# A change to a kernel

A Trainium2 kernel in raw Bass. Each change is traced through the code before it is run; then its result is given, and at the end why.

## The inputs

The reference program's inputs, by name, type and shape:

~~~text
x: float32 [1250, 512]
src: int32 [41250]
dst: int32 [41250]
edge_weight: float32 [41250]
L0_gnn_W_gcn: float32 [512, 128]
L0_gnn_b_gcn: float32 [128]
L0_gnn_W_fc: float32 [512, 128]
L0_gnn_b_fc: float32 [512]
L0_ffn_Wr: float32 [512, 8]
L0_ffn_W1: float32 [8, 512, 256]
L0_ffn_W2: float32 [8, 256, 512]
~~~

## The kernel

This version passes the check below. Parts that the changes do not touch are left out, as marked.

~~~python
from contextlib import ExitStack
import numpy as np
import concourse.bass as bass
from concourse import mybir
ALU = mybir.AluOpType
ACT = mybir.ActivationFunctionType
AX = mybir.AxisListType
F32 = mybir.dt.float32
F16 = mybir.dt.float16
BF16 = mybir.dt.bfloat16
I32 = mybir.dt.int32
P = 128
NODES, DIM, HID = 1250, 512, 128
EDGES = 41250
EXPERTS, FFN = 8, 256
EPS = 1e-5
KD = DIM // P
KF = FFN // P
TILES = -(-NODES // P)
LAST_ROWS = NODES - (TILES - 1) * P
PAD_NODES = TILES * P
GROUP = 16
GROUPS = 7
CHUNKS = 3
CT = GROUP * GROUPS
SPAN = P // GROUP
KEYS = TILES * SPAN
assert CT * CHUNKS * P >= EDGES and CT <= P
FULL_TILES = EDGES // P
REST = EDGES - FULL_TILES * P
LAST_FULL = FULL_TILES - 2 * CT
STEP = GROUP * P * NODES // EDGES
SLACK = 28
CHUNK_STEP = STEP * GROUPS
WINDOW = (GROUPS - 1) * STEP + P
assert WINDOW <= 512
HCOLS = (CHUNKS - 1) * CHUNK_STEP + WINDOW
X_PARTS = [(0, 3), (3, 6), (6, TILES)]
NODE_TILES = [(0, 3), (3, 3), (6, 4)]
for _c, (_a, _n) in enumerate(NODE_TILES[:-1]):
    assert (_a + _n) * P <= (_c + 1) * CHUNK_STEP - SLACK
def schedule():
    ready, begun, order = [], [], []
    for g in range(CHUNKS * GROUPS + 1):
        if g and g % GROUPS == 0:
            a, n = NODE_TILES[g // GROUPS - 1]
            ready += list(range(a, a + n))
        order.append((g, advance(ready, begun)))
    while ready or begun:
        order.append((None, advance(ready, begun)))
    return order
NODE_STEPS = 4
def advance(ready, begun):
    nodes = [tuple(item) for item in begun]
    for item in list(begun):
        item[1] += 1
        if item[1] == NODE_STEPS:
            begun.remove(item)
    if ready:
        nodes.append((ready[0], 0))
        begun.append([ready.pop(0), 1])
    return nodes
SCHEDULE = schedule()
WS = 256.0
QUAD = 4
BATCH = 8
PAIRS = BATCH // 2
TOP = 2
SLOT_TILES = (TOP * NODES + EXPERTS * (P - 1)) // P
SLOTS = SLOT_TILES * P
BIG = float(1 << 20)
C_ID = 0
C_IOTA = C_ID + P
C_REP = C_IOTA + P
C_MASK = C_REP + P
C_START = C_MASK + GROUPS
C_DL = C_START + CHUNKS
C_LT = C_DL + 1
C_TRI = C_LT + EXPERTS * EXPERTS
C_VALID = C_TRI + P
C_M = C_VALID + TILES
C_TOKEN = C_M + SLOT_TILES * EXPERTS
NCONST = C_TOKEN + TILES
def constants():
# ... lines 85 to 87 left out
    c[:, C_IOTA:C_IOTA + P] = p[None, :]
    c[:CT, C_REP:C_REP + P] = (p[:CT, None] % GROUP) == (p[None, :] // SPAN)
    c[:CT, C_MASK:C_MASK + GROUPS] = (p[:CT, None] // GROUP) == np.arange(GROUPS)[None, :]
    c[:CT, C_START:C_START + CHUNKS] = (p[:CT, None] // GROUP) * STEP + np.arange(CHUNKS)[None, :] * CHUNK_STEP - SLACK
    c[:, C_DL] = p % SPAN
    i = np.arange(EXPERTS)
    c[:, C_LT:C_LT + 64] = (i[None, :] < i[:, None]).astype(np.float32).reshape(1, 64)
# ... lines 95 to 100 left out
def gnn_moe_kernel(nc, x, src, dst, ew, w_gcn, b_gcn, w_fc, b_fc, w_r, w1, w2, const, out):
    ctx = ExitStack()
    with ctx:
        def sb(name, shape, dt=F32):
            return ctx.enter_context(nc.sbuf_tensor(name, shape, dt))
        def sem(name):
            return ctx.enter_context(nc.semaphore(name))
        cst = sb("cst", [P, NCONST])
        xs = sb("xs", [P, TILES, DIM])
        src_i = sb("src_i", [CT, CHUNKS, P], I32)
        dst_i = sb("dst_i", [CT, CHUNKS, P], I32)
        w_row = sb("w_row", [CT, CHUNKS, P])
        ROW_KEY, ROW_LO, ROW_W = range(3)
        rows = sb("rows", [CT, 3, CHUNKS, P])
# ... lines 115 to 118 left out
        bad_row = sb("bad_row", [1, 2])
        flag = sb("flag", [1, 1], I32)
        B_KEY, B_LO, B_W = 0, 1, 2
        edge_b = sb("edge_b", [P, 5, CHUNKS * CT], BF16)
        w_rem = sb("w_rem", [P, 2, CT])
        dval = sb("dval", [P, CHUNKS * GROUPS])
        iota_b = sb("iota_b", [P, P, 2], BF16)
        one_src = sb("one_src", [P, 2, PAIRS, P, 2], BF16)
        one_key = sb("one_key", [P, PAIRS, KEYS, 2], BF16)
        key_w = sb("key_w", [P, 2, 3, PAIRS, KEYS, 2], BF16)
        adj = sb("adj", [P, 2, TILES, GROUP * SPAN])
        part_h = sb("part_h", [P, HID])
        one_dst = sb("one_dst", [P, 2, P])
        hT = sb("hT", [P, HCOLS])
        wg = sb("wg", [P, KD, HID])
        wfc = sb("wfc", [P, KD, HID])
        wfcT = sb("wfcT", [P, DIM])
        bg = sb("bg", [P, 1])
        bfc = sb("bfc", [1, DIM])
        wr = sb("wr", [P, KD, EXPERTS])
        xg = sb("xg", [P, TILES, HID])
        stats = sb("stats", [P, TILES, 6])
# ... lines 141 to 143 left out
        nmr = sb("nmr", [P, TILES])
        xn = sb("xn", [P, TILES, DIM])
        xT = sb("xT", [P, 2, KD, P])
        ones = sb("ones", [1, P])
        stage = sb("stage", [P, 2, KD * FFN])
        w1_h = sb("w1_h", [P, EXPERTS, 2, KD, FFN], F16)
        w2_h = sb("w2_h", [P, EXPERTS, 2, KF, DIM], F16)
# ... lines 151 to 164 left out
        before = sb("before", [P, EXPERTS, EXPERTS])
        first = sb("first", [P, EXPERTS])
        first_slot = sb("first_slot", [P, EXPERTS])
        after = sb("after", [P, EXPERTS])
# ... lines 169 to 174 left out
        expert_f = sb("expert_f", [1, SLOT_TILES])
        expert_i = sb("expert_i", [1, SLOT_TILES], I32)
        place = sb("place", [P, 2, TOP, TILES], I32)
        place_b = sb("place_b", [P, 2, TOP, TILES], BF16)
        one_row = sb("one_row", [P, TOP, TILES // 2, P, 2], BF16)
        one_tile = sb("one_tile", [P, TOP, TILES, SLOT_TILES], BF16)
        node_at = sb("node_at", [P, TOP, TILES, SLOT_TILES], F16)
        tile_b = sb("tile_b", [P, SLOT_TILES], BF16)
        node_i = sb("node_i", [P, SLOT_TILES], I32)
        SB = 3
        xt_in = sb("xt_in", [P, SB, DIM])
# ... lines 186 to 190 left out
        def edge_scratch(i, dt=F32):
            v = spare[0:CT, i * CHUNKS * P:(i + 1) * CHUNKS * P]
            return (v if dt == F32 else v.bitcast(dt)).rearrange("p (c e) -> p c e", c=CHUNKS)
        lo_i, hi_i = edge_scratch(0, I32), edge_scratch(1, I32)
        dl, rel, clip, ok_span, ok_win = (edge_scratch(i) for i in range(2, 7))
        YB = TILES // TOP
# ... lines 197 to 201 left out
        bank = [ctx.enter_context(nc.psum_tensor(f"bank{i}", [P, 512], F32)) for i in range(8)]
        ADJ = bank[0:2]
        AGG = bank[2]
        FC, TURN, LOGIT, POS, HT = bank[3], bank[4], bank[5], bank[6], bank[7]
        XT, HPRE, Y = bank[0:2], bank[2:4], bank[4:6]
        s_const, s_edges, s_w = sem("const_in"), sem("edges_in"), sem("w_in")
        s_x = [sem(f"x_in{i}") for i in range(3)]
        s_out = [sem("out_done0"), sem("out_done1")]
        s_pad = sem("pads_cleared")
        s_stage = [sem("stage_in0"), sem("stage_in1")]
        s_split = sem("expert_weights_split")
        s_scaled = sem("expert_weights_scaled")
        s_whi = sem("expert_weights_high")
# ... lines 215 to 218 left out
        s_edgesc = sem("edge_scalars_ready")
# ... lines 220 to 225 left out
        s_xn = sem("normalised_ready")
        s_xnT = sem("normalised_transposed")
        s_xT = sem("transposed_copied")
        s_xT2 = sem("second_transposed_copied")
        s_xn2 = sem("second_normalised_ready")
        s_xg_ps = sem("xg_product")
        s_xg = sem("xg_ready")
        s_wfcT_ps = sem("wfc_transposed")
        s_wfcT = sem("wfc_ready")
        s_bfc_ps = sem("bfc_broadcast")
        s_xb = sem("x_plus_bias")
        s_okey = sem("key_one_hots_ready")
        s_one = sem("one_hots_ready")
        s_adj_ps = sem("adjacency_product")
        s_adj = sem("adjacency_copied")
# ... lines 241 to 243 left out
        s_comb = sem("window_product")
        s_hT = sem("aggregate_added")
# ... lines 246 to 281 left out
        def carve(rows_, n):
            cut[0] += n
            return spare[0:rows_, cut[0] - n:cut[0]]
# ... lines 285 to 290 left out
        x_rows = nc.dram_tensor("x_rows", [PAD_NODES, DIM], F32, kind="Internal").ap()
        y_slots = nc.dram_tensor("y_slots", [SLOTS, DIM], F32, kind="Internal").ap()
        block = ctx.enter_context(nc.Block())
        def edge_view(a, t0, n):
            return a[t0 * P:(t0 + n) * P].rearrange("(t e) -> t e", e=P)
        EDGE_DMAS = 3 * (CHUNKS + 1)
        W_DMAS = 5
        @block.sync
        def _(sp):
            def load_x(i, a, b):
                sp.dma_start(xs[:, a:b, :], x[a * P:b * P, :].rearrange("(t p) d -> p t d", p=P)).then_inc(s_x[i], 16)
            load_x(0, *X_PARTS[0])
            sp.wait_ge(s_pad, 1)
            for a, t in ((src, src_i), (dst, dst_i), (ew, w_row)):
                for c in range(CHUNKS):
                    n = CT if c < CHUNKS - 1 else LAST_FULL
                    sp.dma_start(t[0:n, c, :], edge_view(a, c * CT, n)).then_inc(s_edges, 16)
                sp.dma_start(t[LAST_FULL:LAST_FULL + 1, CHUNKS - 1, 0:REST],
                             a[FULL_TILES * P:EDGES].rearrange("(t e) -> t e", t=1)).then_inc(s_edges, 16)
            sp.dma_start(cst[:, :], const[:, :]).then_inc(s_const, 16)
            load_x(1, *X_PARTS[1])
            sp.wait_ge(s_pad, 2)
            load_x(2, X_PARTS[2][0], TILES - 1)
            sp.dma_start(xs[0:LAST_ROWS, TILES - 1, :], x[(TILES - 1) * P:NODES, :]).then_inc(s_x[2], 16)
            sp.dma_start(wg[:, :, :], w_gcn.rearrange("(k p) h -> p k h", p=P)).then_inc(s_w, 16)
            sp.dma_start(wfc[:, :, :], w_fc.rearrange("(k p) h -> p k h", p=P)).then_inc(s_w, 16)
            sp.dma_start(bg[:, :], b_gcn.rearrange("(p a) -> p a", a=1)).then_inc(s_w, 16)
            sp.dma_start(bfc[:, :], b_fc.rearrange("(a n) -> a n", a=1)).then_inc(s_w, 16)
            sp.dma_start(wr[:, :, :], w_r.rearrange("(k p) e -> p k e", p=P)).then_inc(s_w, 16)
            for n in range(2 * EXPERTS):
                e = n // 2
                if n >= 2:
                    sp.wait_ge(s_split, n - 1)
                w = w1[e].rearrange("(k p) f -> p k f", p=P) if n % 2 == 0 else w2[e].rearrange("(k p) d -> p k d", p=P)
                sp.dma_start(stage[:, n % 2, :].rearrange("p (k f) -> p k f", k=KD if n % 2 == 0 else KF), w)\
                  .then_inc(s_stage[n % 2], 16)
            for t in range(TILES):
                sp.wait_ge(s_xn2, t + 1)
                sp.dma_start(x_rows[t * P:(t + 1) * P, :], xn[:, t, :]).then_inc(s_rowout, 16)
            for m in range(SLOT_TILES):
                sp.wait_ge(s_ysb, m + 1)
                sp.dma_start(y_slots[m * P:(m + 1) * P, :], y_sb[:, m % SB, :]).then_inc(s_yout[m % SB], 16)
            for t in range(TILES):
                sp.wait_ge(s_res, t + 1)
                r = P if t < TILES - 1 else LAST_ROWS
                sp.dma_start(out[t * P:t * P + r, :], res[0:r, t % 2, :]).then_inc(s_out[t % 2], 16)
            for i in range(2):
                sp.wait_ge(s_out[i], 16 * (TILES // 2))
        @block.gpsimd
        def _(pool):
            for t in (src_i, dst_i):
                pool.memset(t[96:CT, CHUNKS - 1, :], 0)
            pool.memset(w_row[96:CT, CHUNKS - 1, :], 0.0).then_inc(s_pad, 1)
            pool.memset(xs[96:P, TILES - 1, :], 0.0).then_inc(s_pad, 1)
            for n in range(2 * EXPERTS):
                pool.wait_ge(s_whi, n + 1)
                dest = (w1_h if n % 2 == 0 else w2_h)[:, n // 2, :, :, :].rearrange("p s k f -> p s (k f)")
                pool.tensor_tensor(dest[:, 1, :], stage[:, n % 2, :], dest[:, 0, :], ALU.subtract).then_inc(s_split, 1)
            pool.wait_ge(s_rowout, 16 * TILES)
            pool.wait_ge(s_node, 1)
            for m in range(SLOT_TILES):
                if m >= SB:
                    pool.wait_ge(s_turn, m - SB + 1)
                pool.indirect_dma_start(out=xt_in[:, m % SB, :], out_offset=None, in_=x_rows[:, :],
                                        in_offset=bass.IndirectOffsetOnAxis(ap=node_i[:, m:m + 1], axis=0))\
                    .then_inc(s_xin[m % SB], 16)
            for i in range(SB):
                pool.wait_ge(s_yout[i], 16 * len(range(i, SLOT_TILES, SB)))
            for t in range(TILES):
                r = P if t < TILES - 1 else LAST_ROWS
                if t >= YB:
                    pool.wait_ge(s_res, t - YB + 1)
                for a in range(TOP):
                    pool.indirect_dma_start(out=y_in[0:r, t % YB, a, :], out_offset=None, in_=y_slots[:, :],
                                            in_offset=bass.IndirectOffsetOnAxis(ap=slot_i[0:r, a, t:t + 1], axis=0))\
                        .then_inc(s_yin[t % YB], 16)
        @block.scalar
        def _(act):
            def split_high(n):
                act.wait_ge(s_stage[n % 2], 16 * (n // 2 + 1))
                act.activation(stage[:, n % 2, :], stage[:, n % 2, :], ACT.Copy, scale=WS).then_inc(s_scaled, 1)
                act.wait_ge(s_scaled, n + 1)
                dest = (w1_h if n % 2 == 0 else w2_h)[:, n // 2, :, :, :].rearrange("p s k f -> p s (k f)")
                act.activation(dest[:, 0, :], stage[:, n % 2, :], ACT.Copy).then_inc(s_whi, 1)
            def copy_xg(t):
                act.wait_ge(s_xg_ps, t + 1)
                act.activation(xg[:, t, :], bank[2 + t % 2][:, 0:HID], ACT.Copy).then_inc(s_xg, 1)
            for i, (a, b) in enumerate(X_PARTS):
                act.wait_ge(s_mv, i + 1)
                act.activation(std[:, a:b], mv[:, a:b, 1], ACT.Sqrt).then_inc(s_std, 1)
                act.wait_ge(s_rstd, i + 1)
                for t in range(a, b):
                    act.activation(xn[:, t, :], xs[:, t, :], ACT.Identity, bias=nmr[:, t:t + 1],
                                   scale=rstd[:, t:t + 1]).then_inc(s_xn, 1)
                    if t >= 3:
                        copy_xg(t - 3)
            for t in range(TILES - 3, TILES):
                copy_xg(t)
            def edge_group(g):
                for i in range(GROUP // QUAD):
                    if i == GROUP // QUAD // 2 and g:
                        copy_agg(g - 1)
                    act.wait_ge(s_adj_ps, g * (GROUP // QUAD) + i + 1)
                    o = adj[:, g % 2, :, QUAD * i * SPAN:QUAD * (i + 1) * SPAN].rearrange("p b (t s) -> p t b s", t=QUAD)
                    act.activation(o, ADJ[i % 2][:, 0:QUAD * KEYS].rearrange("p (t b s) -> p t b s", t=QUAD, s=SPAN),
                                   ACT.Copy).then_inc(s_adj, 1)
            def copy_agg(g):
                act.wait_ge(s_agg_ps, g + 1)
                act.activation(part_h[:, :], AGG[:, 0:HID], ACT.Copy).then_inc(s_agg, 1)
            def node_step(t, k):
                if k == 0:
                    act.wait_ge(s_mv, 3 + t + 1)
                    act.activation(std[:, t:t + 1], mv[:, t, 1:2], ACT.Sqrt).then_inc(s_std, 1)
                if k == 1:
                    act.wait_ge(s_rstd, 3 + t + 1)
                    act.activation(xn[:, t, :], xs[:, t, :], ACT.Identity, bias=nmr[:, t:t + 1],
                                   scale=rstd[:, t:t + 1]).then_inc(s_xn2, 1)
                if k == 2:
                    act.wait_ge(s_xnT, TILES + t + 1)
                    if t >= 2:
                        act.wait_ge(s_lg_ps, t - 1)
                    act.activation(xT[:, t % 2, :, :], TURN[:, :].rearrange("p (k n) -> p k n", k=KD), ACT.Copy)\
                       .then_inc(s_xT2, 1)
            for g, nodes in SCHEDULE:
                if g is not None and g < CHUNKS * GROUPS:
                    edge_group(g)
                    if g < 2 * EXPERTS:
                        split_high(g)
                elif g is not None:
                    copy_agg(g - 1)
                for t, k in nodes:
                    node_step(t, k)
            act.wait_ge(s_sub, 1)
            act.activation(pr[:, :, :], lg[:, :, :], ACT.Exp).then_inc(s_exp, 1)
            def turned_high(m):
                act.wait_ge(s_turn, m + 1)
                if m >= SB:
                    act.wait_ge(s_h, m - SB + 1)
                act.activation(xT_h[:, m % SB, 0, :, :], XT[m % 2][:, :].rearrange("p (k n) -> p k n", k=KD),
                               ACT.Copy).then_inc(s_xh, 1)
            def gelu(m):
                act.wait_ge(s_h, m + 1)
                if m >= SB:
                    act.wait_ge(s_hl, m - SB + 1)
                    act.wait_ge(s_hh, m - SB + 1)
                act.activation(hid[:, m % SB, :, :], HPRE[m % 2][:, 0:KF * P].rearrange("p (k n) -> p k n", k=KF),
                               ACT.Gelu, scale=1.0 / WS).then_inc(s_gelu, 1)
            def copy_y(m):
                act.wait_ge(s_y, m + 1)
                if m >= SB:
                    act.wait_ge(s_yout[m % SB], 16 * (m // SB))
                act.activation(y_sb[:, m % SB, :], Y[m % 2][:, :], ACT.Copy, scale=1.0 / WS).then_inc(s_ysb, 1)
# ... lines 443 to 450 left out
        def _(dve):
            steps = [0]
            def step(ins):
                steps[0] += 1
                ins.then_inc(dv, 1)
                dve.wait_ge(dv, steps[0])
            def norm_stats(a, b):
                for t in range(a, b):
                    ins = dve.bn_stats(stats[:, t, :], xs[:, t, :])
                step(ins)
                for t in range(a, b):
                    ins = dve.bn_aggr(mv[:, t, :], stats[:, t, :])
                step(ins)
                dve.tensor_scalar(mv[:, a:b, 1], mv[:, a:b, 1], EPS, None, ALU.add).then_inc(s_mv, 1)
            def norm_scale(a, b, count):
                dve.wait_ge(s_std, count + 1)
                step(dve.reciprocal(rstd[:, a:b], std[:, a:b]))
                dve.scalar_tensor_tensor(out=nmr[:, a:b], in0=mv[:, a:b, 0], scalar=-1.0,
                                         in1=rstd[:, a:b], op0=ALU.mult, op1=ALU.mult).then_inc(s_rstd, 1)
            def norm_x(i):
                dve.wait_ge(s_x[i], 16 if i < 2 else 32)
                norm_stats(*X_PARTS[i])
                norm_scale(*X_PARTS[i], i)
            def copy_xT(t):
                dve.wait_ge(s_xnT, t + 1)
                if t >= 2:
                    dve.wait_ge(s_xg_ps, t - 1)
                dve.tensor_copy(xT[:, t % 2, :, :], bank[t % 2][:, :].rearrange("p (k n) -> p k n", k=KD))\
                   .then_inc(s_xT, 1)
            dve.wait_ge(s_edges, 16 * EDGE_DMAS)
            dve.wait_ge(s_const, 16)
            dve.wait_ge(s_pad, 1)
            dve.tensor_scalar(lo_i[:, :, :], src_i[:, :, :], P - 1, None, ALU.bitwise_and)
            dve.tensor_scalar(hi_i[:, :, :], src_i[:, :, :], 7, None, ALU.logical_shift_right)
# ... lines 485 to 493 left out
            step(dve.tensor_tensor(ok_span[:, :, :], clip[:, :, :], dl[:, :, :], ALU.is_equal))
            step(dve.tensor_scalar(clip[:, :, :], rel[:, :, :], 0.0, float(P - 1), ALU.max, ALU.min))
            step(dve.tensor_tensor(ok_win[:, :, :], clip[:, :, :], rel[:, :, :], ALU.is_equal))
            step(dve.tensor_tensor(ok_span[:, :, :], ok_span[:, :, :], ok_win[:, :, :], ALU.mult))
            step(dve.tensor_tensor(rows[:, ROW_W, :, :], w_row[:, :, :], ok_span[:, :, :], ALU.mult))
            dve.tensor_tensor(start_sel[:, :, :],
                              start_rel[:, :].rearrange("p (c o) -> p c o", o=1).broadcast_to([CT, CHUNKS, GROUPS]),
                              cst[0:CT, C_MASK:C_MASK + GROUPS].rearrange("p (o j) -> p o j", o=1)
# ... lines 502 to 507 left out
            dve.tensor_copy(tile_b[:, :], iota[:, 0:SLOT_TILES])
            dve.tensor_copy(tri_b[:, :], cst[:, C_TRI:C_TRI + P])
            dve.memset(ones_b[:, :], 1.0)
            dve.memset(ones[:, :], 1.0)
            dve.memset(chosen_b[:, :, :], 0.0)
            dve.wait_ge(s_w, 16 * W_DMAS)
            step(dve.memset(hT[:, :], 0.0))
            dve.tensor_scalar(hT[:, :], hT[:, :], bg[:, 0:1], None, ALU.add).then_inc(s_prep, 1)
            dve.wait_ge(s_badT, 1)
            step(dve.tensor_reduce(bad_row[:, 0:1], bank[6][0:1, 0:P], AX.X, ALU.max))
# ... lines 518 to 522 left out
            for c in range(CHUNKS):
                col = slice(c * CT, (c + 1) * CT)
                w = bank[3 + c][:, 2 * CT:3 * CT]
                dve.tensor_copy(edge_b[:, 0:2, col], bank[3 + c][:, 0:2 * CT].rearrange("p (a t) -> p a t", a=2))
                step(dve.tensor_copy(edge_b[:, B_W, col], w))
                step(dve.tensor_tensor(w_rem[:, 0, :], w, edge_b[:, B_W, col], ALU.subtract))
                step(dve.tensor_copy(edge_b[:, B_W + 1, col], w_rem[:, 0, :]))
                dve.tensor_tensor(edge_b[:, B_W + 2, col], w_rem[:, 0, :], edge_b[:, B_W + 1, col],
                                  ALU.subtract).then_inc(s_edgesc, 1)
                dve.wait_ge(s_edgesc, c + 1)
            norm_x(0)
            norm_x(1)
            for t in range(3):
                copy_xT(t)
            norm_x(2)
            for t in range(3, TILES):
                copy_xT(t)
            dve.wait_ge(s_bfc_ps, 1)
            dve.wait_ge(s_xn, TILES)
            for t in range(TILES):
                dve.tensor_tensor(xs[:, t, :], xs[:, t, :], bank[7][:, :], ALU.add).then_inc(s_xb, 1)
            dve.wait_ge(s_wfcT_ps, 1)
            dve.tensor_copy(wfcT[:, :], bank[6][:, :]).then_inc(s_wfcT, 1)
            slow = dve.value_load(flag[0:1, 0:1], min_val=0, max_val=1)
            with dve.If(slow > 0):
                dve.tensor_copy(slow_f[:, 0, :, :], src_i[:, :, :])
# ... lines 549 to 577 left out
            dve.end_ifs()
            def edge_group(g):
                for i in range(GROUP // BATCH):
                    b = g * (GROUP // BATCH) + i
                    r = b % 2
                    if b >= 2:
                        dve.wait_ge(s_adj_ps, (b - 1) * (BATCH // QUAD))
                    t0 = b * BATCH
                    def edges(a):
                        return edge_b[:, a, t0:t0 + BATCH].rearrange("p (q o u) -> p q o u", o=1, u=2)
                    def labels(n):
                        return iota_b[:, 0:n, :].rearrange("p (o n) u -> p o n u", o=1).broadcast_to([P, PAIRS, n, 2])
                    if b:
                        dve.wait_ge(s_one, b)
                    dve.tensor_tensor(one_key[:, :, :, :], labels(KEYS),
                                      edges(B_KEY).broadcast_to([P, PAIRS, KEYS, 2]), ALU.is_equal).then_inc(s_okey, 1)
                    dve.tensor_tensor(one_src[:, r, :, :, :], labels(P),
                                      edges(B_LO).broadcast_to([P, PAIRS, P, 2]), ALU.is_equal)
                    dve.wait_ge(s_okey, b + 1)
                    for k in range(3):
                        ins = dve.tensor_tensor(key_w[:, r, k, :, :, :], one_key[:, :, :, :],
                                                edges(B_W + k).broadcast_to([P, PAIRS, KEYS, 2]), ALU.mult)
                    ins.then_inc(s_one, 1)
                if g >= 2:
                    dve.wait_ge(s_comb, g - 1)
                dve.tensor_scalar(one_dst[:, g % 2, :], iota, dval[:, g:g + 1], None, ALU.is_equal).then_inc(s_odst, 1)
            def add_chunk(c):
                dve.wait_ge(s_comb, (c + 1) * GROUPS)
                cols = slice(c * CHUNK_STEP, c * CHUNK_STEP + WINDOW)
                dve.tensor_tensor(hT[:, cols], HT[:, 0:WINDOW], hT[:, cols], ALU.add).then_inc(s_hT, 1)
                dve.wait_ge(s_hT, c + 1)
            def node_step(t, k):
                if k == 0:
                    dve.wait_ge(s_fc, t + 1)
                    step(dve.tensor_tensor(xs[:, t, :], FC[:, :], xs[:, t, :], ALU.add))
                    norm_stats(t, t + 1)
                if k == 1:
                    norm_scale(t, t + 1, 3 + t)
                if k == 3:
                    dve.wait_ge(s_lg_ps, t + 1)
                    dve.tensor_copy(lg[:, t, :], LOGIT[:, 0:EXPERTS]).then_inc(s_lg, 1)
            for g, nodes in SCHEDULE:
                if g is not None:
                    if g < CHUNKS * GROUPS:
                        edge_group(g)
                    if g and g % GROUPS == 0:
                        add_chunk(g // GROUPS - 1)
                for t, k in nodes:
                    node_step(t, k)
            def along(t2, inner):
                return t2.rearrange("p (n o) -> p n o", o=1).broadcast_to([P, TILES, inner])
            dve.wait_ge(s_lg, TILES)
            step(dve.tensor_reduce(mx[:, :], lg[:, :, :], AX.X, ALU.max))
            dve.tensor_tensor(lg[:, :, :], lg[:, :, :], along(mx[:, :], EXPERTS), ALU.subtract).then_inc(s_sub, 1)
            dve.wait_ge(s_exp, 1)
            step(dve.tensor_reduce(sm[:, :], pr[:, :, :], AX.X, ALU.add))
# ... lines 634 to 700 left out
            def turned_low(m):
                dve.wait_ge(s_xh, m + 1)
                if m >= SB:
                    dve.wait_ge(s_h, m - SB + 1)
                dve.tensor_tensor(xT_h[:, m % SB, 1, :, :], XT[m % 2][:, :].rearrange("p (k n) -> p k n", k=KD),
                                  xT_h[:, m % SB, 0, :, :], ALU.subtract).then_inc(s_xl, 1)
# ... lines 707 to 731 left out
        def _(pe):
# ... lines 733 to 749 left out
            def product_x(t):
                pe.wait_ge(s_xT, t + 1)
                if t >= 2:
                    pe.wait_ge(s_xg, t - 1)
                if t == 1:
                    pe.wait_ge(s_edgesc, 1)
                for k in range(KD):
                    ins = pe.matmul(bank[2 + t % 2][:, 0:HID], xT[:, t % 2, k, :], wg[:, k, :],
                                    start=(k == 0), stop=(k == KD - 1))
                ins.then_inc(s_xg_ps, 1)
            for t in range(TILES + 1):
                if t < TILES:
                    turn_x(t)
                if t:
                    product_x(t - 1)
            pe.wait_ge(s_dval, 1)
            pe.matmul(bank[7][:, :], ones[0:1, :], bfc[:, :],
                      start=True, stop=True).then_inc(s_bfc_ps, 1)
            pe.wait_ge(s_flag, 1)
            for k in range(KD):
                ins = pe.transpose(bank[6][:, k * P:(k + 1) * P], wfc[:, k, :], ident)
            ins.then_inc(s_wfcT_ps, 1)
            slow = pe.value_load(flag[0:1, 0:1], min_val=0, max_val=1)
            with pe.If(slow > 0):
# ... lines 774 to 804 left out
            def edge_group(g):
                for i in range(GROUP):
                    t = g * GROUP + i
                    if i == BATCH and g:
                        aggregate(g - 1)
                    if i % BATCH == 0:
                        pe.wait_ge(s_one, t // BATCH + 1)
                    if i % QUAD == 0 and t >= 2 * QUAD:
                        pe.wait_ge(s_adj, t // QUAD - 1)
                    o = ADJ[i // QUAD % 2][:, i % QUAD * KEYS:(i % QUAD + 1) * KEYS]
                    r, q, u = t // BATCH % 2, i % BATCH // 2, i % 2
                    for k in range(3):
                        ins = pe.matmul(o, one_src[:, r, q, :, u], key_w[:, r, k, q, :, u],
                                        start=(k == 0), stop=(k == 2))
                    if i % QUAD == QUAD - 1:
                        ins.then_inc(s_adj_ps, 1)
            def aggregate(g):
                pe.wait_ge(s_adj, (g + 1) * (GROUP // QUAD))
                if g >= 1:
                    pe.wait_ge(s_agg, g)
                for b in range(TILES):
                    ins = pe.matmul(AGG[:, 0:HID], adj[:, g % 2, b, :], xg[:, b, :], start=(b == 0), stop=(b == TILES - 1))
                ins.then_inc(s_agg_ps, 1)
            def combine(g):
                j = g % GROUPS
                pe.wait_ge(s_agg, g + 1)
                pe.wait_ge(s_odst, g + 1)
                if j == 0 and g:
                    pe.wait_ge(s_hT, g // GROUPS)
                pe.matmul(HT[:, j * STEP:j * STEP + P], part_h[:, :], one_dst[:, g % 2, :], start=(j == 0),
                          stop=(j == GROUPS - 1), skip_group_check=True).then_inc(s_comb, 1)
            def node_step(t, k):
                if k == 0:
                    if t:
                        pe.wait_ge(s_mv, 3 + t)
                    pe.wait_ge(s_hT, next(c for c, (a, n) in enumerate(NODE_TILES) if t < a + n) + 1)
                    pe.matmul(FC[:, :], hT[:, SLACK + t * P:SLACK + (t + 1) * P], wfcT[:, :],
                              start=True, stop=True).then_inc(s_fc, 1)
                if k == 2:
                    pe.wait_ge(s_xn2, t + 1)
                    if t:
                        pe.wait_ge(s_xT2, t)
                    for k in range(KD):
                        ins = pe.transpose(TURN[:, k * P:(k + 1) * P], xn[:, t, k * P:(k + 1) * P], ident)
                    ins.then_inc(s_xnT, 1)
                elif k == 3:
                    pe.wait_ge(s_xT2, t + 1)
                    if t:
                        pe.wait_ge(s_lg, t)
                    for k in range(KD):
                        ins = pe.matmul(LOGIT[:, 0:EXPERTS], xT[:, t % 2, k, :], wr[:, k, :],
                                        start=(k == 0), stop=(k == KD - 1))
                    ins.then_inc(s_lg_ps, 1)
            for g, nodes in SCHEDULE:
                if g is not None:
                    if g < CHUNKS * GROUPS:
                        edge_group(g)
                    else:
                        aggregate(g - 1)
                    if g:
                        combine(g - 1)
                for t, k in nodes:
                    node_step(t, k)
            pe.wait_ge(s_chosen, 1)
# ... lines 869 to 925 left out
_INS = ["x", "src", "dst", "edge_weight", "L0_gnn_W_gcn", "L0_gnn_b_gcn", "L0_gnn_W_fc", "L0_gnn_b_fc",
        "L0_ffn_Wr", "L0_ffn_W1", "L0_ffn_W2"]
def kernel(**inputs):
# ... lines 929 to 932 left out
    for name in _INS:
        a = np.ascontiguousarray(inputs[name])
        arrays[f"in_{name}"] = a
        args.append(nc.dram_tensor(f"in_{name}", a.shape, mybir.dt.from_np(a.dtype), kind="ExternalInput").ap())
    arrays["in_constants"] = constants()
    args.append(nc.dram_tensor("in_constants", (P, NCONST), F32, kind="ExternalInput").ap())
    out = nc.dram_tensor("out", (NODES, DIM), F32, kind="ExternalOutput").ap()
# ... lines 940 to 943 left out
~~~

## The check

Each version is built for the chip and then run in the instruction-level simulator with its race detector on. The run must end, and the outputs must be finite and agree with the reference within bounds. A version can fail by a data race, a semaphore race, a deadlock, NaN or inf, wrong values, a read of memory that it has not written, or a refusal by the build. The simulator fills memory that was never written with NaN and refuses most reads of bytes that still belong to an earlier tile. The race detector takes semaphore waits and drains, with what follows from them, as order. Queue order serves between TensorE's matmuls and transposes, except in the row-tile case below; on another engine it does not order a compute instruction's write after an earlier compute instruction's read, whatever the distance. It also counts as data races, when nothing orders them, two engines on one PSUM bank and 32-partition quadrant, reads included; two matmuls from different row tiles of one tiling mode into one bank and quadrant; and two Pool instructions in which different Q7 cores both read or both write the same 16 partitions, the cores being counted from each operand's start partition. A wait on an engine's compute instruction covers its earlier compute instructions. Most reads of SBUF or PSUM bytes last written under another tensor's name are refused, padding included.

## Change 1, to the kernel above

~~~diff
--- before.py
+++ after.py
@@ -31,23 +31,23 @@
 LAST_FULL = FULL_TILES - 2 * CT
 STEP = GROUP * P * NODES // EDGES
 SLACK = 28
-CHUNK_STEP = STEP * GROUPS
-WINDOW = (GROUPS - 1) * STEP + P
-assert WINDOW <= 512
-HCOLS = (CHUNKS - 1) * CHUNK_STEP + WINDOW
+ALL_GROUPS = CHUNKS * GROUPS
+HCOLS = (ALL_GROUPS - 1) * STEP + P
 X_PARTS = [(0, 3), (3, 6), (6, TILES)]
-NODE_TILES = [(0, 3), (3, 3), (6, 4)]
-for _c, (_a, _n) in enumerate(NODE_TILES[:-1]):
-    assert (_a + _n) * P <= (_c + 1) * CHUNK_STEP - SLACK
+SUMS = [(0, 5), (5, 6), (11, 6), (17, 4)]
+assert all((n - 1) * STEP + P <= 512 for _, n in SUMS) and sum(n for _, n in SUMS) == ALL_GROUPS
+SUM_OF = [s for s, (_, n) in enumerate(SUMS) for _ in range(n)]
+SUM_ENDS = [a + n for a, n in SUMS]
+COMPLETE = [(e * STEP - SLACK) // P for e in SUM_ENDS[:-1]] + [TILES]
 def schedule():
     ready, begun, order = [], [], []
-    for g in range(CHUNKS * GROUPS + 1):
-        if g and g % GROUPS == 0:
-            a, n = NODE_TILES[g // GROUPS - 1]
-            ready += list(range(a, a + n))
-        order.append((g, advance(ready, begun)))
+    for g in range(ALL_GROUPS + 1):
+        for i, e in enumerate(SUM_ENDS):
+            if g == min(e + 1, ALL_GROUPS):
+                ready += list(range(COMPLETE[i - 1] if i else 0, COMPLETE[i]))
+        order.append(advance(ready, begun))
     while ready or begun:
-        order.append((None, advance(ready, begun)))
+        order.append(advance(ready, begun))
     return order
 NODE_STEPS = 4
 def advance(ready, begun):
@@ -61,6 +61,8 @@
         begun.append([ready.pop(0), 1])
     return nodes
 SCHEDULE = schedule()
+W_SCALE = 4096.0
+W_MAX = 8.0
 WS = 256.0
 QUAD = 4
 BATCH = 8
@@ -88,7 +90,7 @@
     c[:, C_IOTA:C_IOTA + P] = p[None, :]
     c[:CT, C_REP:C_REP + P] = (p[:CT, None] % GROUP) == (p[None, :] // SPAN)
     c[:CT, C_MASK:C_MASK + GROUPS] = (p[:CT, None] // GROUP) == np.arange(GROUPS)[None, :]
-    c[:CT, C_START:C_START + CHUNKS] = (p[:CT, None] // GROUP) * STEP + np.arange(CHUNKS)[None, :] * CHUNK_STEP - SLACK
+    c[:CT, C_START:C_START + CHUNKS] = (p[:CT, None] // GROUP) * STEP + np.arange(CHUNKS)[None, :] * (GROUPS * STEP) - SLACK
     c[:, C_DL] = p % SPAN
     i = np.arange(EXPERTS)
     c[:, C_LT:C_LT + 64] = (i[None, :] < i[:, None]).astype(np.float32).reshape(1, 64)
@@ -119,13 +121,12 @@
         bad_row = sb("bad_row", [1, 2])
         flag = sb("flag", [1, 1], I32)
         B_KEY, B_LO, B_W = 0, 1, 2
-        edge_b = sb("edge_b", [P, 5, CHUNKS * CT], BF16)
-        w_rem = sb("w_rem", [P, 2, CT])
+        edge_b = sb("edge_b", [P, 4, CHUNKS * CT], F16)
         dval = sb("dval", [P, CHUNKS * GROUPS])
-        iota_b = sb("iota_b", [P, P, 2], BF16)
-        one_src = sb("one_src", [P, 2, PAIRS, P, 2], BF16)
-        one_key = sb("one_key", [P, PAIRS, KEYS, 2], BF16)
-        key_w = sb("key_w", [P, 2, 3, PAIRS, KEYS, 2], BF16)
+        iota_b = sb("iota_b", [P, P, 2], F16)
+        one_src = sb("one_src", [P, 2, PAIRS, P, 2], F16)
+        one_key = sb("one_key", [P, PAIRS, KEYS, 2], F16)
+        key_w = sb("key_w", [P, 2, 2, PAIRS, KEYS, 2], F16)
         adj = sb("adj", [P, 2, TILES, GROUP * SPAN])
         part_h = sb("part_h", [P, HID])
         one_dst = sb("one_dst", [P, 2, P])
@@ -134,7 +135,7 @@
         wfc = sb("wfc", [P, KD, HID])
         wfcT = sb("wfcT", [P, DIM])
         bg = sb("bg", [P, 1])
-        bfc = sb("bfc", [1, DIM])
+        bfc = sb("bfc", [P, DIM])
         wr = sb("wr", [P, KD, EXPERTS])
         xg = sb("xg", [P, TILES, HID])
         stats = sb("stats", [P, TILES, 6])
@@ -144,7 +145,6 @@
         nmr = sb("nmr", [P, TILES])
         xn = sb("xn", [P, TILES, DIM])
         xT = sb("xT", [P, 2, KD, P])
-        ones = sb("ones", [1, P])
         stage = sb("stage", [P, 2, KD * FFN])
         w1_h = sb("w1_h", [P, EXPERTS, 2, KD, FFN], F16)
         w2_h = sb("w2_h", [P, EXPERTS, 2, KF, DIM], F16)
@@ -175,11 +175,11 @@
         expert_f = sb("expert_f", [1, SLOT_TILES])
         expert_i = sb("expert_i", [1, SLOT_TILES], I32)
         place = sb("place", [P, 2, TOP, TILES], I32)
-        place_b = sb("place_b", [P, 2, TOP, TILES], BF16)
-        one_row = sb("one_row", [P, TOP, TILES // 2, P, 2], BF16)
-        one_tile = sb("one_tile", [P, TOP, TILES, SLOT_TILES], BF16)
+        place_b = sb("place_b", [P, 2, TOP, TILES], F16)
+        one_row = sb("one_row", [P, TOP, TILES // 2, P, 2], F16)
+        one_tile = sb("one_tile", [P, TOP, TILES, SLOT_TILES], F16)
         node_at = sb("node_at", [P, TOP, TILES, SLOT_TILES], F16)
-        tile_b = sb("tile_b", [P, SLOT_TILES], BF16)
+        tile_b = sb("tile_b", [P, SLOT_TILES], F16)
         node_i = sb("node_i", [P, SLOT_TILES], I32)
         SB = 3
         xt_in = sb("xt_in", [P, SB, DIM])
@@ -208,6 +208,7 @@
         s_x = [sem(f"x_in{i}") for i in range(3)]
         s_out = [sem("out_done0"), sem("out_done1")]
         s_pad = sem("pads_cleared")
+        s_clear = sem("aggregate_cleared")
         s_stage = [sem("stage_in0"), sem("stage_in1")]
         s_split = sem("expert_weights_split")
         s_scaled = sem("expert_weights_scaled")
@@ -232,7 +233,6 @@
         s_xg = sem("xg_ready")
         s_wfcT_ps = sem("wfc_transposed")
         s_wfcT = sem("wfc_ready")
-        s_bfc_ps = sem("bfc_broadcast")
         s_xb = sem("x_plus_bias")
         s_okey = sem("key_one_hots_ready")
         s_one = sem("one_hots_ready")
@@ -299,7 +299,6 @@
         def _(sp):
             def load_x(i, a, b):
                 sp.dma_start(xs[:, a:b, :], x[a * P:b * P, :].rearrange("(t p) d -> p t d", p=P)).then_inc(s_x[i], 16)
-            load_x(0, *X_PARTS[0])
             sp.wait_ge(s_pad, 1)
             for a, t in ((src, src_i), (dst, dst_i), (ew, w_row)):
                 for c in range(CHUNKS):
@@ -307,15 +306,11 @@
                     sp.dma_start(t[0:n, c, :], edge_view(a, c * CT, n)).then_inc(s_edges, 16)
                 sp.dma_start(t[LAST_FULL:LAST_FULL + 1, CHUNKS - 1, 0:REST],
                              a[FULL_TILES * P:EDGES].rearrange("(t e) -> t e", t=1)).then_inc(s_edges, 16)
-            sp.dma_start(cst[:, :], const[:, :]).then_inc(s_const, 16)
-            load_x(1, *X_PARTS[1])
             sp.wait_ge(s_pad, 2)
             load_x(2, X_PARTS[2][0], TILES - 1)
             sp.dma_start(xs[0:LAST_ROWS, TILES - 1, :], x[(TILES - 1) * P:NODES, :]).then_inc(s_x[2], 16)
-            sp.dma_start(wg[:, :, :], w_gcn.rearrange("(k p) h -> p k h", p=P)).then_inc(s_w, 16)
             sp.dma_start(wfc[:, :, :], w_fc.rearrange("(k p) h -> p k h", p=P)).then_inc(s_w, 16)
-            sp.dma_start(bg[:, :], b_gcn.rearrange("(p a) -> p a", a=1)).then_inc(s_w, 16)
-            sp.dma_start(bfc[:, :], b_fc.rearrange("(a n) -> a n", a=1)).then_inc(s_w, 16)
+            sp.dma_start(bfc[:, :], b_fc.rearrange("(a n) -> a n", a=1).broadcast_to([P, DIM])).then_inc(s_w, 16)
             sp.dma_start(wr[:, :, :], w_r.rearrange("(k p) e -> p k e", p=P)).then_inc(s_w, 16)
             for n in range(2 * EXPERTS):
                 e = n // 2
@@ -342,6 +337,12 @@
                 pool.memset(t[96:CT, CHUNKS - 1, :], 0)
             pool.memset(w_row[96:CT, CHUNKS - 1, :], 0.0).then_inc(s_pad, 1)
             pool.memset(xs[96:P, TILES - 1, :], 0.0).then_inc(s_pad, 1)
+            pool.wait_ge(s_pad, 2)
+            pool.memset(hT[:, :], 0.0).then_inc(s_clear, 1)
+            pool.wait_ge(s_w, 16 * W_DMAS)
+            for t in range(TILES):
+                pool.wait_ge(s_xn, t + 1)
+                pool.tensor_tensor(xs[:, t, :], xs[:, t, :], bfc[:, :], ALU.add).then_inc(s_xb, 1)
             for n in range(2 * EXPERTS):
                 pool.wait_ge(s_whi, n + 1)
                 dest = (w1_h if n % 2 == 0 else w2_h)[:, n // 2, :, :, :].rearrange("p s k f -> p s (k f)")
@@ -366,6 +367,12 @@
                         .then_inc(s_yin[t % YB], 16)
         @block.scalar
         def _(act):
+            act.dma_start(cst[:, :], const[:, :]).then_inc(s_const, 16)
+            for i in range(2):
+                a, b = X_PARTS[i]
+                act.dma_start(xs[:, a:b, :], x[a * P:b * P, :].rearrange("(t p) d -> p t d", p=P)).then_inc(s_x[i], 16)
+            act.dma_start(bg[:, :], b_gcn.rearrange("(p a) -> p a", a=1)).then_inc(s_w, 16)
+            act.dma_start(wg[:, :, :], w_gcn.rearrange("(k p) h -> p k h", p=P)).then_inc(s_w, 16)
             def split_high(n):
                 act.wait_ge(s_stage[n % 2], 16 * (n // 2 + 1))
                 act.activation(stage[:, n % 2, :], stage[:, n % 2, :], ACT.Copy, scale=WS).then_inc(s_scaled, 1)
@@ -375,6 +382,12 @@
             def copy_xg(t):
                 act.wait_ge(s_xg_ps, t + 1)
                 act.activation(xg[:, t, :], bank[2 + t % 2][:, 0:HID], ACT.Copy).then_inc(s_xg, 1)
+            def copy_xT(t):
+                act.wait_ge(s_xnT, t + 1)
+                if t >= 2:
+                    act.wait_ge(s_xg_ps, t - 1)
+                act.activation(xT[:, t % 2, :, :], bank[t % 2][:, :].rearrange("p (k n) -> p k n", k=KD), ACT.Copy)\
+                   .then_inc(s_xT, 1)
             for i, (a, b) in enumerate(X_PARTS):
                 act.wait_ge(s_mv, i + 1)
                 act.activation(std[:, a:b], mv[:, a:b, 1], ACT.Sqrt).then_inc(s_std, 1)
@@ -382,18 +395,27 @@
                 for t in range(a, b):
                     act.activation(xn[:, t, :], xs[:, t, :], ACT.Identity, bias=nmr[:, t:t + 1],
                                    scale=rstd[:, t:t + 1]).then_inc(s_xn, 1)
+                    if t >= 1:
+                        copy_xT(t - 1)
                     if t >= 3:
                         copy_xg(t - 3)
+            copy_xT(TILES - 1)
             for t in range(TILES - 3, TILES):
                 copy_xg(t)
+            act.wait_ge(s_wfcT_ps, 1)
+            act.activation(wfcT[:, :], bank[6][:, :], ACT.Copy).then_inc(s_wfcT, 1)
             def edge_group(g):
                 for i in range(GROUP // QUAD):
                     if i == GROUP // QUAD // 2 and g:
                         copy_agg(g - 1)
+                        if g < 2 * EXPERTS + 1:
+                            split_high(g - 1)
+                        for t, k in SCHEDULE[g - 1]:
+                            node_step(t, k)
                     act.wait_ge(s_adj_ps, g * (GROUP // QUAD) + i + 1)
                     o = adj[:, g % 2, :, QUAD * i * SPAN:QUAD * (i + 1) * SPAN].rearrange("p b (t s) -> p t b s", t=QUAD)
                     act.activation(o, ADJ[i % 2][:, 0:QUAD * KEYS].rearrange("p (t b s) -> p t b s", t=QUAD, s=SPAN),
-                                   ACT.Copy).then_inc(s_adj, 1)
+                                   ACT.Copy, scale=1.0 / W_SCALE).then_inc(s_adj, 1)
             def copy_agg(g):
                 act.wait_ge(s_agg_ps, g + 1)
                 act.activation(part_h[:, :], AGG[:, 0:HID], ACT.Copy).then_inc(s_agg, 1)
@@ -411,13 +433,10 @@
                         act.wait_ge(s_lg_ps, t - 1)
                     act.activation(xT[:, t % 2, :, :], TURN[:, :].rearrange("p (k n) -> p k n", k=KD), ACT.Copy)\
                        .then_inc(s_xT2, 1)
-            for g, nodes in SCHEDULE:
-                if g is not None and g < CHUNKS * GROUPS:
-                    edge_group(g)
-                    if g < 2 * EXPERTS:
-                        split_high(g)
-                elif g is not None:
-                    copy_agg(g - 1)
+            for g in range(ALL_GROUPS):
+                edge_group(g)
+            copy_agg(ALL_GROUPS - 1)
+            for nodes in SCHEDULE[ALL_GROUPS - 1:]:
                 for t, k in nodes:
                     node_step(t, k)
             act.wait_ge(s_sub, 1)
@@ -471,12 +490,6 @@
                 dve.wait_ge(s_x[i], 16 if i < 2 else 32)
                 norm_stats(*X_PARTS[i])
                 norm_scale(*X_PARTS[i], i)
-            def copy_xT(t):
-                dve.wait_ge(s_xnT, t + 1)
-                if t >= 2:
-                    dve.wait_ge(s_xg_ps, t - 1)
-                dve.tensor_copy(xT[:, t % 2, :, :], bank[t % 2][:, :].rearrange("p (k n) -> p k n", k=KD))\
-                   .then_inc(s_xT, 1)
             dve.wait_ge(s_edges, 16 * EDGE_DMAS)
             dve.wait_ge(s_const, 16)
             dve.wait_ge(s_pad, 1)
@@ -494,8 +507,9 @@
             step(dve.tensor_tensor(ok_span[:, :, :], clip[:, :, :], dl[:, :, :], ALU.is_equal))
             step(dve.tensor_scalar(clip[:, :, :], rel[:, :, :], 0.0, float(P - 1), ALU.max, ALU.min))
             step(dve.tensor_tensor(ok_win[:, :, :], clip[:, :, :], rel[:, :, :], ALU.is_equal))
+            dve.tensor_scalar(clip[:, :, :], w_row[:, :, :], -W_MAX, W_MAX, ALU.max, ALU.min)
             step(dve.tensor_tensor(ok_span[:, :, :], ok_span[:, :, :], ok_win[:, :, :], ALU.mult))
-            step(dve.tensor_tensor(rows[:, ROW_W, :, :], w_row[:, :, :], ok_span[:, :, :], ALU.mult))
+            step(dve.tensor_tensor(rows[:, ROW_W, :, :], clip[:, :, :], ok_span[:, :, :], ALU.mult))
             dve.tensor_tensor(start_sel[:, :, :],
                               start_rel[:, :].rearrange("p (c o) -> p c o", o=1).broadcast_to([CT, CHUNKS, GROUPS]),
                               cst[0:CT, C_MASK:C_MASK + GROUPS].rearrange("p (o j) -> p o j", o=1)
@@ -508,10 +522,9 @@
             dve.tensor_copy(tile_b[:, :], iota[:, 0:SLOT_TILES])
             dve.tensor_copy(tri_b[:, :], cst[:, C_TRI:C_TRI + P])
             dve.memset(ones_b[:, :], 1.0)
-            dve.memset(ones[:, :], 1.0)
             dve.memset(chosen_b[:, :, :], 0.0)
             dve.wait_ge(s_w, 16 * W_DMAS)
-            step(dve.memset(hT[:, :], 0.0))
+            dve.wait_ge(s_clear, 1)
             dve.tensor_scalar(hT[:, :], hT[:, :], bg[:, 0:1], None, ALU.add).then_inc(s_prep, 1)
             dve.wait_ge(s_badT, 1)
             step(dve.tensor_reduce(bad_row[:, 0:1], bank[6][0:1, 0:P], AX.X, ALU.max))
@@ -524,25 +537,12 @@
                 col = slice(c * CT, (c + 1) * CT)
                 w = bank[3 + c][:, 2 * CT:3 * CT]
                 dve.tensor_copy(edge_b[:, 0:2, col], bank[3 + c][:, 0:2 * CT].rearrange("p (a t) -> p a t", a=2))
-                step(dve.tensor_copy(edge_b[:, B_W, col], w))
-                step(dve.tensor_tensor(w_rem[:, 0, :], w, edge_b[:, B_W, col], ALU.subtract))
-                step(dve.tensor_copy(edge_b[:, B_W + 1, col], w_rem[:, 0, :]))
-                dve.tensor_tensor(edge_b[:, B_W + 2, col], w_rem[:, 0, :], edge_b[:, B_W + 1, col],
-                                  ALU.subtract).then_inc(s_edgesc, 1)
+                step(dve.tensor_scalar(edge_b[:, B_W, col], w, W_SCALE, None, ALU.mult))
+                dve.scalar_tensor_tensor(out=edge_b[:, B_W + 1, col], in0=w, scalar=W_SCALE, in1=edge_b[:, B_W, col],
+                                         op0=ALU.mult, op1=ALU.subtract).then_inc(s_edgesc, 1)
                 dve.wait_ge(s_edgesc, c + 1)
-            norm_x(0)
-            norm_x(1)
-            for t in range(3):
-                copy_xT(t)
-            norm_x(2)
-            for t in range(3, TILES):
-                copy_xT(t)
-            dve.wait_ge(s_bfc_ps, 1)
-            dve.wait_ge(s_xn, TILES)
-            for t in range(TILES):
-                dve.tensor_tensor(xs[:, t, :], xs[:, t, :], bank[7][:, :], ALU.add).then_inc(s_xb, 1)
-            dve.wait_ge(s_wfcT_ps, 1)
-            dve.tensor_copy(wfcT[:, :], bank[6][:, :]).then_inc(s_wfcT, 1)
+            for i in range(len(X_PARTS)):
+                norm_x(i)
             slow = dve.value_load(flag[0:1, 0:1], min_val=0, max_val=1)
             with dve.If(slow > 0):
                 dve.tensor_copy(slow_f[:, 0, :, :], src_i[:, :, :])
@@ -578,6 +578,11 @@
             dve.end_ifs()
             def edge_group(g):
                 for i in range(GROUP // BATCH):
+                    if i == 1 and g:
+                        if g - 1 in SUM_ENDS:
+                            add_sum(SUM_ENDS.index(g - 1))
+                        for t, k in SCHEDULE[g - 1]:
+                            node_step(t, k)
                     b = g * (GROUP // BATCH) + i
                     r = b % 2
                     if b >= 2:
@@ -594,18 +599,19 @@
                     dve.tensor_tensor(one_src[:, r, :, :, :], labels(P),
                                       edges(B_LO).broadcast_to([P, PAIRS, P, 2]), ALU.is_equal)
                     dve.wait_ge(s_okey, b + 1)
-                    for k in range(3):
+                    for k in range(2):
                         ins = dve.tensor_tensor(key_w[:, r, k, :, :, :], one_key[:, :, :, :],
                                                 edges(B_W + k).broadcast_to([P, PAIRS, KEYS, 2]), ALU.mult)
                     ins.then_inc(s_one, 1)
                 if g >= 2:
                     dve.wait_ge(s_comb, g - 1)
                 dve.tensor_scalar(one_dst[:, g % 2, :], iota, dval[:, g:g + 1], None, ALU.is_equal).then_inc(s_odst, 1)
-            def add_chunk(c):
-                dve.wait_ge(s_comb, (c + 1) * GROUPS)
-                cols = slice(c * CHUNK_STEP, c * CHUNK_STEP + WINDOW)
-                dve.tensor_tensor(hT[:, cols], HT[:, 0:WINDOW], hT[:, cols], ALU.add).then_inc(s_hT, 1)
-                dve.wait_ge(s_hT, c + 1)
+            def add_sum(i):
+                dve.wait_ge(s_comb, SUM_ENDS[i])
+                n = (SUMS[i][1] - 1) * STEP + P
+                cols = slice(SUMS[i][0] * STEP, SUMS[i][0] * STEP + n)
+                dve.tensor_tensor(hT[:, cols], HT[:, 0:n], hT[:, cols], ALU.add).then_inc(s_hT, 1)
+                dve.wait_ge(s_hT, i + 1)
             def node_step(t, k):
                 if k == 0:
                     dve.wait_ge(s_fc, t + 1)
@@ -616,12 +622,12 @@
                 if k == 3:
                     dve.wait_ge(s_lg_ps, t + 1)
                     dve.tensor_copy(lg[:, t, :], LOGIT[:, 0:EXPERTS]).then_inc(s_lg, 1)
-            for g, nodes in SCHEDULE:
-                if g is not None:
-                    if g < CHUNKS * GROUPS:
-                        edge_group(g)
-                    if g and g % GROUPS == 0:
-                        add_chunk(g // GROUPS - 1)
+            for g in range(ALL_GROUPS):
+                edge_group(g)
+            for t, k in SCHEDULE[ALL_GROUPS - 1]:
+                node_step(t, k)
+            add_sum(len(SUMS) - 1)
+            for nodes in SCHEDULE[ALL_GROUPS:]:
                 for t, k in nodes:
                     node_step(t, k)
             def along(t2, inner):
@@ -763,8 +769,6 @@
                 if t:
                     product_x(t - 1)
             pe.wait_ge(s_dval, 1)
-            pe.matmul(bank[7][:, :], ones[0:1, :], bfc[:, :],
-                      start=True, stop=True).then_inc(s_bfc_ps, 1)
             pe.wait_ge(s_flag, 1)
             for k in range(KD):
                 ins = pe.transpose(bank[6][:, k * P:(k + 1) * P], wfc[:, k, :], ident)
@@ -813,9 +817,9 @@
                         pe.wait_ge(s_adj, t // QUAD - 1)
                     o = ADJ[i // QUAD % 2][:, i % QUAD * KEYS:(i % QUAD + 1) * KEYS]
                     r, q, u = t // BATCH % 2, i % BATCH // 2, i % 2
-                    for k in range(3):
+                    for k in range(2):
                         ins = pe.matmul(o, one_src[:, r, q, :, u], key_w[:, r, k, q, :, u],
-                                        start=(k == 0), stop=(k == 2))
+                                        start=(k == 0), stop=(k == 1))
                     if i % QUAD == QUAD - 1:
                         ins.then_inc(s_adj_ps, 1)
             def aggregate(g):
@@ -826,18 +830,18 @@
                     ins = pe.matmul(AGG[:, 0:HID], adj[:, g % 2, b, :], xg[:, b, :], start=(b == 0), stop=(b == TILES - 1))
                 ins.then_inc(s_agg_ps, 1)
             def combine(g):
-                j = g % GROUPS
+                j = g - SUMS[SUM_OF[g]][0]
                 pe.wait_ge(s_agg, g + 1)
                 pe.wait_ge(s_odst, g + 1)
                 if j == 0 and g:
-                    pe.wait_ge(s_hT, g // GROUPS)
+                    pe.wait_ge(s_hT, SUM_OF[g])
                 pe.matmul(HT[:, j * STEP:j * STEP + P], part_h[:, :], one_dst[:, g % 2, :], start=(j == 0),
-                          stop=(j == GROUPS - 1), skip_group_check=True).then_inc(s_comb, 1)
+                          stop=(g + 1 in SUM_ENDS), skip_group_check=True).then_inc(s_comb, 1)
             def node_step(t, k):
                 if k == 0:
                     if t:
                         pe.wait_ge(s_mv, 3 + t)
-                    pe.wait_ge(s_hT, next(c for c, (a, n) in enumerate(NODE_TILES) if t < a + n) + 1)
+                    pe.wait_ge(s_hT, next(i for i, n in enumerate(COMPLETE) if t < n) + 1)
                     pe.matmul(FC[:, :], hT[:, SLACK + t * P:SLACK + (t + 1) * P], wfcT[:, :],
                               start=True, stop=True).then_inc(s_fc, 1)
                 if k == 2:
@@ -855,14 +859,13 @@
                         ins = pe.matmul(LOGIT[:, 0:EXPERTS], xT[:, t % 2, k, :], wr[:, k, :],
                                         start=(k == 0), stop=(k == KD - 1))
                     ins.then_inc(s_lg_ps, 1)
-            for g, nodes in SCHEDULE:
-                if g is not None:
-                    if g < CHUNKS * GROUPS:
-                        edge_group(g)
-                    else:
-                        aggregate(g - 1)
-                    if g:
-                        combine(g - 1)
+            for g, nodes in enumerate(SCHEDULE):
+                if g < ALL_GROUPS:
+                    edge_group(g)
+                elif g == ALL_GROUPS:
+                    aggregate(g - 1)
+                if 1 <= g <= ALL_GROUPS:
+                    combine(g - 1)
                 for t, k in nodes:
                     node_step(t, k)
             pe.wait_ge(s_chosen, 1)
~~~

### Trace

**Step 1. Hunks in order.**
- Constants: `CHUNK_STEP`, `WINDOW` and `NODE_TILES` give way to `ALL_GROUPS`, `SUMS`, `SUM_OF`, `SUM_ENDS`, `COMPLETE`, and a new `schedule()`.
- `edge_b` (5 to 4 planes), `iota_b`, the one-hots, `place_b` and `tile_b` become F16. `key_w` has 2 weight parts. `w_rem` and `ones` go. `bfc` becomes [128, 512].
- Semaphores: `s_clear` is new and `s_bfc_ps` is gone.
- SP loses the loads of cst, xs parts 0 and 1, wg and bg; ACT issues them.
- Pool clears hT and adds bfc into xs.
- ACT takes `copy_xT` and the wfcT copy, and runs split and node steps inside the next `edge_group`.
- DVE clips weights, splits them in two, and runs `add_sum` and node steps between its batches.
- PE drops the bfc matmul, uses two products per tile, and changes `combine` and the node gates.

**Step 2. Constants.** STEP = 2560000 // 41250 = 62. HCOLS = 20*62 + 128 = 1368, as before. The sum widths are 376, 438, 438 and 314, at columns 0, 310, 682 and 1054, ending at 376, 748, 1120 and 1368. All fit 512 fp32 in bank 7. COMPLETE = [282//128, 654//128, 1026//128, 10] = [2, 5, 8, 10]. Tile 1 ends at 284 < 310, tile 4 at 668 < 682, and tile 7 at 1052 < 1054, so each released tile is final and disjoint from the next `add_sum`.

**Step 3. Schedule by hand.** Tiles become ready at g = 6 (0,1), 12 (2,3,4), 18 (5,6,7) and 21 (8,9). Entry 6 is (0,0); entry 7 is (0,1),(1,0); entry 14 is (2,2),(3,1),(4,0); entry 20 is (5,2),(6,1),(7,0); entry 21 is (5,3),(6,2),(7,1),(8,0); entry 25 is (9,3). DVE and ACT run entries 0 to 19 inside groups 1 to 20, then 20 onward. Nothing is skipped or doubled.

**Step 4. Does the lag deadlock at a sum boundary?** DVE at g=6 runs `add_sum(0)`, waiting `s_comb` 5. `combine(4)` is at the end of PE group 5 and needs `s_agg` 5, given in ACT group 5. `combine(5)` in PE group 6 has j=0 and waits `s_hT` 1, just supplied. `add_sum(1)` at g=12 waits 11, and `add_sum(2)` at g=18 waits 17; both combines are in the previous PE group. At the tail, DVE does entry 20, where (7,0) needs `s_fc` 8 from PE group 20. Then `add_sum(3)` waits 21, from `combine(20)`, which waits `s_agg` 21 from ACT's final `copy_agg(20)`. PE's (8,0) wants `s_hT` 4 after that. No cycle appears.

**Step 5. ACT in the middle of a group.** After two ADJ copies ACT waits for aggregate(g-1), which PE issues at i=8, behind quads 0 and 1. PE's quad 3 needs `s_adj` 4g+2, already reached. Entry g-1's k=0 waits `s_mv` from DVE between its batches, which needs `s_fc` from PE group g-1. k=1 needs `s_rstd`, whose `s_std` ACT gave a group earlier. k=2 needs PE's transpose at the end of g-1, which needed `s_xn2` from ACT group g-1. PE's k=3 needs `s_xT2` from ACT group g's middle, before the end of PE group g. The 16 calls `split_high(g - 1)` run at g=1 to 16, complete.

**Step 6. The front pipeline.** ACT order is xn(t), copy_xT(t-1), copy_xg(t-3). For t=5, copy_xT(4) needs turn(4), behind product(2), which needs `s_xT` 3 and `s_xg` 1. ACT has already given 4 and 2. At the end, copy_xT(9) needs product(7), wanting `s_xg` 6 when 7 exists. xT slot reuse is closed by `act.wait_ge(s_xg_ps, t - 1)`. Part of turn_x is unseen; its semaphores are unchanged. DVE's norm_x(1) waits only for ACT and blocks none of this.

**Step 7. wg before product_x.** Formerly DVE's s_xT carried the `s_w` wait. Is that lost? ACT waits `s_mv`, which DVE increments after `dve.wait_ge(s_w, 16 * W_DMAS)`; the order still follows. The five DMAs are bg and wg on ACT, and wfc, bfc and wr on SP, so 80 is the full count and no smaller wait is printed.

**Step 8. Pool and xs.** The first memsets start at partition 96 and the hT memset at 0, so different Q7 cores write partition 96. `pool.wait_ge(s_pad, 2)` separates them. Each add waits `s_xn` t+1, hence ACT's read and, through `s_mv`, DVE's statistics and the loads. Both inputs and the output are SBUF, legal for Pool, and bfc is behind `s_w`.

**Step 9. DVE's later read of xs.** No printed wait names `s_xb`; PE lines are left out. Does a printed chain exist? Pool increments `s_split` after all ten adds. SP waits `s_split` 1 before loading stage n=2, and ACT waits that load in split_high(2) at g=3. ACT's later `s_adj` reaches PE, and PE's `s_fc` 1 at g=6 reaches DVE. The read is ordered even without the unseen wait.

**Step 10. hT.** `s_clear` precedes the bias add, whose completion later `step` waits cover. Each `add_sum` waits its own `s_hT`, ordering the overlaps at 310 to 376 and similar.

**Step 11. PSUM.** combine with j=0 has start=True and clears bank 7's bits; later ones accumulate on overlap and overwrite new columns, as the Trainium skill's PSUM page describes. DVE's read ends before the next j=0 through `s_hT`. Removing bfc's matmul removes a user of bank 7. ADJ banks 0 and 1 are free because product_x(9) waited `s_xT` 10. Bank 3 (FC) was read by copy_xg(9), before any `s_adj`. FC reuse waits `s_mv`, TURN `s_xT2`, LOGIT `s_lg`. part_h is rewritten only after `s_agg_ps`, behind combine(g-2) in PE order.

**Step 12. Numbers.** Clipped |w| ≤ 8 times 4096 is 32768, finite in F16. The remainder gives roughly 22 bits together, and ACT scales back by 1/4096. Keys below 80, labels below 128 and slot tiles up to 27 are exact. The new clip write follows a `step` that finished its readers, and the next `step` covers it before the read. Whether a clipped weight raises the slow flag is unseen. `scalar_tensor_tensor` has one PSUM input.

**Step 13. Removed waits and space.** DVE no longer waits `s_xnT`, `s_bfc_ps`, `s_wfcT_ps` or `s_xn`. Its first edge writes go to SBUF one-hots of their own names, read by DVE's own `key_w` multiply and by later products, so none depended on those waits. SBUF use shrinks: key_w alone by 2560 bytes, and bfc already occupied its bytes on every partition.

**Step 14. Weighing.** No fault was found. The riskiest new access is Pool's write of xs against DVE's node read. It is closed by `sp.wait_ge(s_split, n - 1)` and what follows from it. What remains is unseen use of `ones` or of the third weight part, and the slow branch. The forecast is a pass.

Verdict before the run: it passes the check (chance of passing: 86 in 100).

### Result

The version passed the check.

## Why change 1 passed

A near version failed with a data race:

~~~text
RaceCondition: Serialization hazard (Pool instruction with Q7 core 0 writing SBUF partitions 96-111 then Pool instruction with Q7 core 6 writing SBUF partitions 96-111): the earlier instruction is Pool instruction #8 and engine Pool is only synchronized with Pool instructions through #4 when the current instruction issues; two Q7 cores both reading, or both writing, the same 16 SBUF partitions at the same time can corrupt data and hang the Pool engine (seen on trn2 hardware). Make the Pool engine wait for the earlier instruction's completion before it issues the current one.
Earlier instruction:
[cut]
~~~

From that version to this one:

~~~diff
--- before.py
+++ after.py
@@ -338,4 +338,5 @@
             pool.memset(w_row[96:CT, CHUNKS - 1, :], 0.0).then_inc(s_pad, 1)
             pool.memset(xs[96:P, TILES - 1, :], 0.0).then_inc(s_pad, 1)
+            pool.wait_ge(s_pad, 2)
             pool.memset(hT[:, :], 0.0).then_inc(s_clear, 1)
             pool.wait_ge(s_w, 16 * W_DMAS)
~~~

The easiest break is Pool's new `pool.memset(hT[:, :], 0.0)`. The memsets before it start at partition 96, so Q7 core 0 serves partitions 96-111 there. The hT memset starts at partition 0, so core 6 serves 96-111. Both write those partitions.

The rule comes from the message: two cores writing the same 16 partitions need Pool to wait for the earlier instruction's completion. The Trainium skill's GPSIMD page supports the missing order: consecutive Pool instructions are no barrier between cores.

The near version differs only by lacking `pool.wait_ge(s_pad, 2)`, and its message names core 0 writing 96-111, then core 6. The pair is likely one of the partition-96 memsets, probably the xs one, and the hT memset; the printed text names neither tensor. In the passing version the value 2 needs both increments, the second from `pool.memset(xs[96:P, TILES - 1, :], 0.0).then_inc(s_pad, 1)`. That wait also covers the earlier src_i, dst_i and w_row memsets. The later Pool adds start at partition 0, so their core map matches that of the hT memset.

On a chip. No chip run of this version is shown, and a pass in the simulator leaves that open.

The trace in hindsight. The forecast was right. Step 8 decided it: it saw that "different Q7 cores write partition 96" and closed the pair with `pool.wait_ge(s_pad, 2)`, as the near version's run confirms. Step 14 put the main risk elsewhere, on Pool's write of xs.

Recounted values hold: sum widths 376, 438, 438, 314; COMPLETE 2, 5, 8, 10; `s_w` 80; key_w smaller by 2560 bytes. Step 13's list of removed DVE waits omits `s_xg_ps`, whose wait moved to ACT with `copy_xT`.

Steps 6, 9 and 12 touch left-out lines. The pass settles, for the checker, the doubts over `ones`, the third weight part and the order of the xs read. It does not show whether a weight beyond 8 takes the slow path: not run.

To carry over. When a full-partition Pool instruction is added after Pool instructions that start at another partition, map the Q7 cores from each operand's start partition. Check that Pool waits on the completion of the last of the earlier ones before issuing it.
